# A change to a kernel

A Trainium2 kernel in raw Bass. Each change is traced through the code before it is run; then its result is given, and at the end why.

## The inputs

The reference program's inputs, by name, type and shape:

~~~text
x: float32 [8, 512, 256]
ctx_1024: float32 [8, 512, 256]
mask_Bx1xSxS2_ik1: int32 [8, 1, 512, 512]
mask_Bx1x1xS2_ff0: float32 [8, 1, 1, 512]
L0_xattn_Wv: float32 [256, 256]
L0_xattn_bv: float32 [256]
L0_xattn_Wk: float32 [256, 256]
L0_xattn_bk: float32 [256]
L0_xattn_Wq: float32 [256, 256]
L0_xattn_bq: float32 [256]
L0_xattn_Wo: float32 [256, 256]
L0_xattn_bo: float32 [256]
L0_ffn_W_router: float32 [256, 4]
L0_ffn_W1: float32 [4, 256, 1024]
L0_ffn_b1: float32 [4, 1024]
L0_ffn_Wo: float32 [1024, 256]
L0_ffn_bo: float32 [256]
L0_ffn_ln_gamma: float32 [256]
L0_ffn_ln_beta: float32 [256]
L1_xattn_ln_g: float32 [256]
L1_xattn_ln_b: float32 [256]
L1_xattn_w_in: float32 [1024, 256]
L1_xattn_wp_w1: float32 [128, 256]
L1_xattn_wp_b1: float32 [128]
L1_xattn_wp_ln_g: float32 [128]
L1_xattn_wp_ln_b: float32 [128]
L1_xattn_wp_w2: float32 [3, 128]
L1_xattn_wp_b2: float32 [3]
L1_xattn_w_out: float32 [256, 1024]
L1_xattn_b_out: float32 [256]
L1_ffn_gate_w: float32 [16, 256]
L1_ffn_up_w: float32 [16, 1024, 256]
L1_ffn_up_b: float32 [16, 1024]
L1_ffn_gw: float32 [16, 1024, 256]
L1_ffn_gb: float32 [16, 1024]
L1_ffn_down_w: float32 [16, 256, 1024]
L1_ffn_down_b: float32 [16, 256]
L1_ffn_sh_gate_w: float32 [512, 256]
L1_ffn_sh_up_w: float32 [512, 256]
L1_ffn_sh_down_w: float32 [256, 512]
L2_xattn_Wq: float32 [256, 256]
L2_xattn_bq: float32 [256]
L2_xattn_Wk: float32 [256, 256]
L2_xattn_bk: float32 [256]
L2_xattn_Wv: float32 [256, 256]
L2_xattn_bv: float32 [256]
L2_xattn_Wo: float32 [256, 256]
L2_xattn_bo: float32 [256]
L2_ffn_w1: float32 [256, 1024]
L2_ffn_b1: float32 [1024]
L2_ffn_w2: float32 [1024, 256]
L2_ffn_b2: float32 [256]
L3_xattn_Wq: float32 [256, 256]
L3_xattn_bq: float32 [256]
L3_xattn_Wkv: float32 [256, 512]
L3_xattn_bkv: float32 [512]
L3_xattn_Wp: float32 [256, 256]
L3_xattn_bp: float32 [256]
L3_ffn_Wg: float32 [256, 8]
L3_ffn_We: float32 [8, 256, 256]
L3_ffn_be: float32 [8, 256]
~~~

## The kernel

This version passes the check below. Parts that the changes do not touch are left out, as marked.

~~~python
from contextlib import ExitStack, contextmanager
import concourse.bass as bass
from concourse import mybir
from concourse.alu_op_type import AluOpType as ALU
ACT = mybir.ActivationFunctionType
F32 = mybir.dt.float32
BF16 = mybir.dt.bfloat16
F32R = mybir.dt.float32r
I32 = mybir.dt.int32
U32 = mybir.dt.uint32
AX_X = mybir.AxisListType.X
P = 128
B = 8
S = 512
D = 256
N_TOK = B * S
TB = S // P
NT = N_TOK // P
# ... lines 19 to 23 left out
def batch_loop(nc, count, sems, build_body):
    with nc.Fori(0, count) as b:
        with nc.Block() as block:
            build_body(block, b)
        for s in sems:
            nc.sync.sem_clear(s)
        nc.all_engine_barrier()
@contextmanager
def stage_semaphores(nc, prefix):
    taken = []
    with ExitStack() as held:
# ... lines 35 to 38 left out
        for s in taken:
            nc.sync.sem_clear(s)
        nc.all_engine_barrier()
def chained(eng, sem, base=0):
    count = [0]
    def link(ins):
        count[0] += 1
        ins.then_inc(sem, 1)
        eng.wait_ge(sem, base + count[0])
    link.count = lambda: count[0]
    return link
# ... lines 50 to 59 left out
    sb = lambda n, s, d=F32: ctx.enter_context(nc.sbuf_tensor(prefix + n, s, d))
# ... lines 61 to 75 left out
        last = nc.vector.bn_stats(f.stats[:, t, :], tile_of(t))
    link(last)
    for t in range(TB):
        last = nc.vector.bn_aggr(f.meanvar[:, t, :], f.stats[:, t, :])
    link(last)
    nc.vector.tensor_scalar(f.var[:], f.meanvar[:, :, 1], eps, None, ALU.add).then_inc(f.var_ready, 1)
def ln_apply(nc, dve, link, f, tile_of, done=1):
# ... lines 83 to 96 left out
def load_split(nc, prefix, items):
    MOST = 2048
    with ExitStack() as ctx:
# ... lines 100 to 106 left out
        with nc.Block() as block:
            @block.sync
            def _(sp):
                for n, (src, _, _) in enumerate(items):
# ... lines 111 to 114 left out
            def _(act):
                for n, (_, high, _) in enumerate(items):
# ... lines 117 to 119 left out
            def _(dve):
                for n, (_, high, low) in enumerate(items):
# ... lines 122 to 124 left out
def product(nc, out, pairs, start=True, stop=True, **kw):
    for n, ((wh, wl), (xh, xl)) in enumerate(pairs):
        nc.tensor.matmul(out, wh, xh, start=start and n == 0, stop=False, **kw)
        nc.tensor.matmul(out, wh, xl, start=False, stop=False, **kw)
        last = nc.tensor.matmul(out, wl, xh, start=False, stop=stop and n == len(pairs) - 1, **kw)
    return last
UNROLL = 2
def batches(eng, step):
    with eng.Fori(0, B // UNROLL) as i:
# ... lines 134 to 137 left out
        sb = lambda n, s, d=F32: ctx.enter_context(nc.sbuf_tensor(prefix + n, s, d))
# ... lines 139 to 190 left out
def moe_top2(nc, A, G):
    E = 8
    UNITS = TB * E // 2
    RING = 4
    with ExitStack() as ctx:
        sb = lambda n, s, d=F32: ctx.enter_context(nc.sbuf_tensor("m3_" + n, s, d))
        psum = lambda n, s, d=F32: ctx.enter_context(nc.psum_tensor("m3_" + n, s, d))
# ... lines 198 to 206 left out
        lower = sb("lower", [P, E, E])
# ... lines 208 to 214 left out
        logits_ready, shifted, exp_ready, y_ready, y_used, chain = (
            sem(n) for n in ("logits_ready", "shifted", "exp_ready", "y_ready", "y_used", "chain"))
        CHAINED = 12 + UNITS
# ... lines 218 to 223 left out
        lower_triangle(nc, lower, E, lower_set)
        with ExitStack() as tmp:
            both_parts(nc, tmp, G, "m3_", A["L3_ffn_be"].rearrange("e d -> (e d)"), be2, ones2)
        with nc.Block() as block:
# ... lines 228 to 257 left out
            def _(dve):
# ... lines 259 to 261 left out
                def step(b, u):
                    link = chained(dve, chain, b * CHAINED)
# ... lines 264 to 267 left out
                    nc.vector.tensor_tensor(gate[:], logits, mx[:].unsqueeze(2).to_broadcast([P, TB, E]),
# ... lines 269 to 272 left out
                    link(nc.vector.tensor_tensor(gate[:], ex[:], rz[:].unsqueeze(2).to_broadcast([P, TB, E]), ALU.mult))
                    rank_experts(nc, link, gate, rank, cmp, eq, lower, E)
# ... lines 275 to 277 left out
                    link(nc.vector.tensor_tensor(disp[:], picked[:], rtotal[:].unsqueeze(2).to_broadcast([P, TB, E]), ALU.mult))
# ... lines 279 to 290 left out
                    assert link.count() == CHAINED, link.count()
                batches(dve, step)
def both_parts(nc, ctx, G, prefix, vector, out2, ones2):
    n = vector.shape[0]
    sb = lambda name, s, d=F32: ctx.enter_context(nc.sbuf_tensor(prefix + name, s, d))
# ... lines 296 to 298 left out
    with nc.Block() as block:
# ... lines 300 to 303 left out
        def _(dve):
            link = chained(dve, step)
            link(nc.vector.memset(rest[:], 1.0))
            link(nc.vector.tensor_copy(ones2[:], rest[:, 0:1].to_broadcast([2, ones2.shape[1]])))
# ... lines 308 to 312 left out
def lower_triangle(nc, lower, E, lower_set):
    with nc.Block() as block:
        @block.gpsimd
        def _(pool):
            nc.gpsimd.memset(lower[:], 1.0).then_inc(lower_set, 1)
            pool.wait_ge(lower_set, 1)
            nc.gpsimd.affine_select(out=lower[:], in_=lower[:], compare_op=ALU.is_gt, fill=0.0, base=0,
                                    pattern=[[1, E], [-1, E]], channel_multiplier=0).then_inc(lower_set, 1)
            pool.wait_ge(lower_set, 2)
def rank_experts(nc, link, score, rank, cmp, eq, lower, E):
    for t in range(TB):
        rows = score[:, t, :].unsqueeze(1).to_broadcast([P, E, E])
        cols = score[:, t, :].unsqueeze(2).to_broadcast([P, E, E])
        nc.vector.tensor_tensor(cmp[:, t], rows, cols, ALU.is_gt)
        last = nc.vector.tensor_tensor(eq[:, t], rows, cols, ALU.is_equal)
    link(last)
    for t in range(TB):
        last = nc.vector.tensor_tensor(eq[:, t], eq[:, t], lower[:], ALU.mult)
# ... lines 331 to 333 left out
def moe_top1(nc, A, G):
    E, F = 4, 1024
# ... lines 336 to 338 left out
    with ExitStack() as ctx:
        sb = lambda n, s, d=F32: ctx.enter_context(nc.sbuf_tensor("m0_" + n, s, d))
        psum = lambda n, s, d=F32: ctx.enter_context(nc.psum_tensor("m0_" + n, s, d))
# ... lines 342 to 354 left out
        lower = sb("lower", [P, E, E])
# ... lines 356 to 370 left out
        h_free, parts_free, y_taken, y_stats_done, y_stats_seen, y_var_ready, y_std_ready, chain, tail_chain = (
            sem(n) for n in ("h_free", "parts_free", "y_taken", "y_stats_done", "y_stats_seen", "y_var_ready", "y_std_ready",
                             "chain", "tail_chain"))
        with ExitStack() as tmp:
            b1_whole = tmp.enter_context(nc.sbuf_tensor("m0_b1_whole", [ROWS, F], F32))
            b1_high = tmp.enter_context(nc.sbuf_tensor("m0_b1_high", [ROWS, F], F32R))
            with nc.Block() as block:
# ... lines 378 to 386 left out
                def _(dve):
                    link = chained(dve, chain)
# ... lines 389 to 395 left out
            nc.sync.sem_clear(chain)
            nc.all_engine_barrier()
        lower_triangle(nc, lower, E, consts_set)
        xe_h, xe_l = sb("xe_h", [P, E, KD, S], F32R), sb("xe_l", [P, E, KD, S], F32R)
        with nc.Block() as block:
# ... lines 401 to 416 left out
        CHAINED = 4
        TAIL = 6
        with nc.Block() as block:
            @block.tensor
            def _(pe):
# ... lines 422 to 444 left out
                def step(b, u):
# ... lines 446 to 458 left out
                    def output(m):
# ... lines 460 to 462 left out
                        for t in range(TB):
                            cols = slice(t * P, (t + 1) * P)
                            last = product(nc, psY[:, t, :], [((h_h[:, m % 2, cols], h_l[:, m % 2, cols]),
                                                               (wo_h[:, m, :], wo_l[:, m, :]))], start=(m == 0 and t % 2 == 0),
                                           stop=(m == MF - 1), skip_group_check=True)
# ... lines 468 to 510 left out
            def _(dve):
# ... lines 512 to 518 left out
                def route(n):
# ... lines 520 to 522 left out
                    link = chained(dve, chain, n * CHAINED)
                    rank_experts(nc, link, logits, rank, cmp, eq, lower, E)
                    assert link.count() == CHAINED, link.count()
# ... lines 526 to 540 left out
                def step(b, u):
# ... lines 542 to 561 left out
                    link = chained(dve, tail_chain, b * TAIL)
# ... lines 563 to 583 left out
                    link(nc.vector.tensor_tensor(y[:, u], y[:, u], gamma[:].unsqueeze(1).to_broadcast([P, TB, D]), ALU.mult))
                    tiles = G.X[:, bass.ds(b * TB, TB), :]
                    link(nc.vector.tensor_tensor(tiles, tiles, y[:, u], ALU.add))
                    assert link.count() == TAIL, link.count()
                batches(dve, step)
def pwl_ffn(nc, A, G):
# ... lines 590 to 595 left out
    with ExitStack() as ctx:
        sb = lambda n, s, d=F32: ctx.enter_context(nc.sbuf_tensor("p2_" + n, s, d))
        psum = lambda n, s, d=F32: ctx.enter_context(nc.psum_tensor("p2_" + n, s, d))
# ... lines 599 to 622 left out
        with nc.Block() as block:
# ... lines 624 to 629 left out
        with nc.Block() as block:
            @block.tensor
            def _(pe):
# ... lines 633 to 642 left out
                def step(b, u):
                    for m in range(MF):
# ... lines 645 to 652 left out
                        for t in range(TB):
                            out = psY[:, t, :]
                            if m == 0:
                                nc.tensor.matmul(out, ones2[:, 0:P], b2[:], start=(t % 2 == 0), stop=False, skip_group_check=True)
                            last = nc.tensor.matmul(out, h[:, m % 2, t * P:(t + 1) * P], w2[:, m, :], start=False,
                                                    stop=(m == MF - 1), skip_group_check=True)
# ... lines 659 to 710 left out
            def _(dve):
# ... lines 712 to 729 left out
                def tail(b):
# ... lines 731 to 733 left out
                    tiles = G.X[:, bass.ds(b * TB, TB), :]
# ... lines 735 to 770 left out
def attention_projections(nc, A, G, nm, q_dram, k_dram, v_dram, w, q_scale):
    STORES = 3 * KD * 16
    with ExitStack() as ctx:
        sb = lambda n, s, d=F32: ctx.enter_context(nc.sbuf_tensor(nm + n, s, d))
        psum = lambda n, s, d=F32: ctx.enter_context(nc.psum_tensor(nm + n, s, d))
# ... lines 776 to 795 left out
        with nc.Block() as block:
# ... lines 797 to 811 left out
        def rounds(eng, step):
            with eng.Fori(0, B // 2) as i:
                for u in range(2):
                    step(i * 2 + u, u, i)
        with nc.Block() as block:
            @block.sync
            def _(sp):
                sp.dma_start(cT[:, 0], ctxT[:, :, 0:S]).then_inc(cT_loaded[0], 16)
                def store_parts(third, parts, dram, stored, b, u):
                    sp.wait_ge(third, b + 1)
                    sp.sem_inc(seen, 1)
                    for n in range(3):
                        for k in range(KD):
                            heads = dram[n, bass.ds(b, 1), :, k * P // DH:(k + 1) * P // DH, :]
                            sp.dma_start(heads.rearrange("a d h t -> (a h) d t"), parts[:, u, n, k, :]).then_inc(stored[u], 16)
                def step(b, u, i):
                    sp.wait_ge(cT_low, b + 1)
                    sp.sem_inc(seen, 1)
                    sp.dma_start(cT[:, 1 - u], ctxT[:, :, bass.ds(((b + 1) % B) * S, S)]).then_inc(cT_loaded[1 - u], 16)
                    sp.wait_ge(v_taken, b + 2)
                    sp.sem_inc(seen, 1)
                    sp.dma_start(v_dram[bass.ds(b, 1)].rearrange("a t p c -> p (a t) c"), V[:, u].rearrange("p t h v -> p t (h v)")
# ... lines 834 to 899 left out
            def _(dve):
# ... lines 901 to 909 left out
                def step(b, u, i):
# ... lines 911 to 915 left out
                    nc.vector.tensor_tensor(V[:, u, :, :, 0:DH], psV[:].rearrange("p t (h d) -> p t h d", h=H),
                                            bv[:].rearrange("p (h d) -> p h d", h=H).unsqueeze(1).to_broadcast([P, TB, H, DH]),
# ... lines 918 to 927 left out
def attention(nc, A, G, nm, w, q_scale, hidden=None, added=None):
# ... lines 929 to 934 left out
    with ExitStack() as ctx:
# ... lines 936 to 940 left out
        sb = lambda n, s, d=F32: ctx.enter_context(nc.sbuf_tensor(nm + n, s, d))
        psum = lambda n, s, d=F32: ctx.enter_context(nc.psum_tensor(nm + n, s, d))
# ... lines 943 to 965 left out
        x_full, x_free, oT_ready, bias_added, chain, e0_ready = (
            sem(n) for n in ("x_full", "x_free", "oT_ready", "bias_added", "chain", "e0_ready"))
        turned_out = sem("turned_out")
        mask_loaded, mask_done, pool_chain = sem("mask_loaded"), sem("mask_done"), sem("pool_chain")
        sems = [a_ready, a_used, max_ready, s_ready, exp_done, head_done, pv_done, o_copied, oh_ready, on_ready, x_full,
                x_free, oT_ready, bias_added, chain, e0_ready, turned_out, mask_loaded, mask_done, pool_chain]
        load_weights(nc, [(wo[:], w.Wo.rearrange("(k p) d -> p k d", p=P)), (bo[:], bcast_row(w.bo))], loaded)
        def load_stacks(sp, par, g, count, b):
            heads = slice(g * GH, (g + count) * GH)
            for first, run in RUNS:
                part = Q_PARTS[first]
                for stack, src in ((qs, q_dram[part:part + 1, bass.ds(b, 1), :, heads, :].rearrange("r a d h t -> r (a d) (h t)")
                                    .to_broadcast([run, DH, count * GH * S])),
                                   (ks, k_dram[0:run, bass.ds(b, 1), :, heads, :].rearrange("r a d h t -> r (a d) (h t)"))):
                    sp.dma_start(stack[first * DH:(first + run) * DH, par, heads, :].rearrange("p h t -> p (h t)"), src
                                 ).then_inc(group_loaded[par][g], 16)
            if added is not None:
                src = added_dram[:, bass.ds(b * S, S)].unsqueeze(1).to_broadcast([3, count * GH, S])
                sp.dma_start(ks[mask_row:mask_row + 3, par, heads, :], src).then_inc(group_loaded[par][g], 16)
        def load_values(sp, par, b):
            sp.dma_start(V[:, par].rearrange("p t h v -> p t (h v)"),
                         v_dram[bass.ds(b, 1)].rearrange("a t p c -> p (a t) c")).then_inc(v_loaded[par], 16)
        if added is not None:
            madd, mparts, mrest = sb("madd", [B, S]), sb("mparts", [B, 3, S], BF16), sb("mrest", [B, S])
            with nc.Block() as block:
# ... lines 991 to 998 left out
                def _(dve):
                    link = chained(dve, chain)
                    dve.wait_ge(loaded, 16 * 3)
                    split_parts(nc, link, madd[:], [mparts[:, i, :] for i in range(3)], mrest[:]).then_inc(set_up, 1)
            nc.sync.sem_clear(chain)
            nc.sync.sem_clear(set_up)
            nc.all_engine_barrier()
        if hidden is not None:
            mask, maskT, score = hidden
            m_int = sb("m_int", [P, TB, S], I32)
# ... lines 1009 to 1016 left out
        def load_mask(sp, which, b):
            sp.dma_start(m_int[:], which[bass.ds(b, 1)].rearrange("a p t s -> p (a t) s")).then_inc(mask_loaded, 16)
        def mask_by_query(link, par):
            link(nc.gpsimd.tensor_scalar(hide_q[:, par], m_int[:], 0.0, HIDDEN, ALU.is_equal, ALU.mult))
            return least_maximum(link, par)
        def least_maximum(link, par):
# ... lines 1023 to 1026 left out
            link(nc.gpsimd.tensor_scalar(least[:, par], lower_half[:, :, 0], 0.0, HIDDEN, ALU.is_equal, ALU.mult))
            return nc.gpsimd.tensor_scalar(least[:, par], least[:, par], score, None, ALU.add)
        def mask_by_key(link, par):
            link(nc.gpsimd.tensor_scalar(is_hidden[:], m_int[:], 0.0, None, ALU.is_equal))
# ... lines 1031 to 1044 left out
        def program(block, i, body):
            steps_of_psX = uses_of(body)
            count = {(what, n): k for k, (_, what, n) in enumerate(steps_of_psX)}
# ... lines 1048 to 1054 left out
            def at(step, *whats):
                return [(what, n, k) for k, (s, what, n) in enumerate(steps_of_psX) if s == step and what in whats]
# ... lines 1057 to 1100 left out
            def _(pool):
                link = chained(pool, pool_chain)
# ... lines 1103 to 1115 left out
                for u in range(LONG):
# ... lines 1117 to 1120 left out
                    if hidden is not None:
                        pool.wait_ge(mask_loaded, 16 * (2 * u + 1))
                        pool.wait_ge(x_free, count[("sums", TB * u + TB - 1)] + 1)
# ... lines 1124 to 1131 left out
            def _(pe):
# ... lines 1133 to 1158 left out
                def values(t, kts):
                    u, h = t // H, t % H
                    for kt in kts:
# ... lines 1162 to 1167 left out
                        for q in range(TB):
                            last = nc.tensor.matmul(psO[q * VP:(q + 1) * VP, h % GH, :], V[:, u % PAIR, kt, h, :],
                                                    pT[:, t % 2, kt, q * P:(q + 1) * P], start=(kt == 0), stop=(kt == TB - 1),
                                                    skip_group_check=True)
# ... lines 1172 to 1219 left out
            def _(act):
                for t in range(steps):
# ... lines 1222 to 1248 left out
                    if t % GH == 1 and GH < t <= n_heads + 1:
                        g = t // GH - 1
                        act.wait_ge(pv_done, (g + 1) * GH)
                        if g > 0:
                            act.wait_ge(x_full, count[("heads", g - 1)] + 1)
# ... lines 1254 to 1266 left out
            def _(dve):
                link = chained(dve, chain)
                def split_maxima(n):
                    par, g = a_par(n // NG), n % NG
                    if hidden is not None:
                        link(nc.vector.tensor_tensor(mx[:, par, g], mx[:, par, g], least[:, par].unsqueeze(1).to_broadcast([P, GH, TB]), ALU.max))
                    link(nc.vector.tensor_scalar(nmx[:], mx[:, par, g].rearrange("p j q -> p q j"), -1.0, None, ALU.mult))
                    if n > 0:
                        dve.wait_ge(x_full, count[("max", n - 1)] + 1)
                    split_parts(nc, link, nmx[:], [nparts[:, :, r, :] for r in range(3)], nrest[:]).then_inc(max_ready, 1)
                    dve.wait_ge(max_ready, n + 1)
                def take_output(n, k):
# ... lines 1279 to 1282 left out
                    if hidden is not None:
                        dve.wait_ge(e0_ready, u + 1)
                        weight = e0_of(u)[:, g].unsqueeze(3).to_broadcast([P, GH, TB, VW])
# ... lines 1286 to 1291 left out
                    nc.vector.tensor_tensor(on[:].rearrange("p q (h d) -> p h q d", h=H)[:, heads], oraw[:, :, :, 0:DH],
                                            rden[:].unsqueeze(3).to_broadcast([P, GH, TB, DH]), ALU.mult).then_inc(on_ready, 1)
                def add_out(n, k):
# ... lines 1295 to 1297 left out
                    tiles = G.X[:, bass.ds((first + u) * TB + 2 * r, 2), :]
# ... lines 1299 to 1306 left out
                for t in range(steps):
# ... lines 1308 to 1311 left out
                    if t < n_heads:
# ... lines 1313 to 1316 left out
                        for half in range(2):
# ... lines 1318 to 1322 left out
                            else:
                                for j in range(2):
                                    q = 2 * half + j
                                    last = nc.vector.tensor_tensor_reduce(
                                        out=scored[:, j], in0=psA[:, n % 2, j, :], in1=hide_q[:, par, q, :], scale=1.0, scalar=HIDDEN,
                                        op0=ALU.add, op1=ALU.max, accum_out=mx[:, par, h // GH, h % GH, q:q + 1])
# ... lines 1329 to 1336 left out
        with nc.Block() as block:
            program(block, 0, body=False)
        for s in sems:
            nc.sync.sem_clear(s)
        nc.all_engine_barrier()
        batch_loop(nc, B // LONG, sems, lambda block, i: program(block, i, body=True))
        with nc.Block() as block:
# ... lines 1344 to 1367 left out
LD = 128
# ... lines 1369 to 1372 left out
        sb = lambda n, s, d=F32: ctx.enter_context(nc.sbuf_tensor("l1_" + n, s, d))
# ... lines 1374 to 1386 left out
def cosine_sums(nc, A, G, z_dram, gsum):
    with ExitStack() as ctx:
        sb = lambda n, s, d=F32: ctx.enter_context(nc.sbuf_tensor("l1s_" + n, s, d))
        psum = lambda n, s, d=F32: ctx.enter_context(nc.psum_tensor("l1s_" + n, s, d))
# ... lines 1391 to 1409 left out
        with nc.Block() as block:
# ... lines 1411 to 1416 left out
        def rounds(eng, step):
            with eng.Fori(0, B // 2) as i:
                for u in range(2):
                    step(i * 2 + u, u, i)
        with nc.Block() as block:
            @block.sync
            def _(sp):
                load = lambda b, s: sp.dma_start(cx[:, s], ctx_rows[bass.ds(b, 1)].rearrange("a p t d -> p (a t) d")).then_inc(cx_loaded[s], 16)
                load(0, 0)
                def step(b, u, i):
# ... lines 1427 to 1429 left out
                    for n in range(2):
                        sp.wait_ge(zT_ready[n], b + 2)
                        sp.sem_inc(set_up, 1)
                        sp.dma_start(z_dram[n].rearrange("(k p) t -> p k t", p=P)[:, :, bass.ds(b * S, S)], zT[:, n]).then_inc(z_stored[n], 16)
# ... lines 1434 to 1438 left out
            def _(pe):
                for m in range(KD):
                    nc.tensor.matmul(psG[:, m, 0:P], zeros[:], zeros[:], start=True, stop=False, skip_group_check=True)
                def step(b, u, i):
                    for n, (z, ready) in enumerate(((zk, zk_ready), (zq, zq_ready))):
# ... lines 1444 to 1449 left out
                    for m in range(KD):
                        half = slice(m * P, (m + 1) * P)
                        for out, z, rhs in ((psG[:, m, 0:D], zq, lambda t: zq[:, u, t, :]), (psG[:, m, D:D + 1], zq, lambda t: ones[:]),
                                            (psG[:, m, D + 1:D + 2], zk, lambda t: ones[:])):
                            for t in range(TB):
                                last = nc.tensor.matmul(out, z[:, u, t, half], rhs(t), start=False, stop=False, skip_group_check=True)
# ... lines 1456 to 1473 left out
            def _(pool):
                def step(b, u, i):
                    link = chained(pool, pool_chain, b * 2)
                    for z, x, ready, done in ((zk, nk, nk_ready, zk_ready), (zq, nq, nq_ready, zq_ready)):
                        pool.wait_ge(ready, b + 2)
                        pool.wait_ge(sums_ready, b + 1)
                        g, o = (v[:].unsqueeze(1).to_broadcast([P, TB, D]) for v in (lng, lnb))
# ... lines 1481 to 1484 left out
            def _(dve):
# ... lines 1486 to 1488 left out
                def moments(r, sources, b):
                    for n, source in enumerate(sources):
# ... lines 1491 to 1527 left out
def cosine_weights(nc, A, G, win, gsum, coef, wwh):
    with ExitStack() as ctx:
        sb = lambda n, s, d=F32: ctx.enter_context(nc.sbuf_tensor("l1w_" + n, s, d))
        psum = lambda n, s, d=F32: ctx.enter_context(nc.psum_tensor("l1w_" + n, s, d))
# ... lines 1532 to 1546 left out
        psC = psum("psC", [P, LH, LD])
        psM = psum("psM", [P, S])
        psN = psum("psN", [P, S])
        loaded, step, chain = sem("loaded"), sem("step"), sem("chain")
# ... lines 1551 to 1555 left out
        with nc.Block() as block:
            @block.tensor
            def _(pe):
# ... lines 1559 to 1571 left out
                for h in range(LH):
                    cols = slice(h * LD, (h + 1) * LD)
                    for k in range(KD):
                        last = nc.tensor.matmul(psC[:, h, :], wc[:, k, cols], u[:, k, cols], start=(k == 0), stop=(k == KD - 1))
# ... lines 1576 to 1599 left out
            def _(dve):
                link = chained(dve, chain)
# ... lines 1602 to 1605 left out
                nc.vector.tensor_tensor(wc[:].rearrange("p k (h d) -> p (k h) d", d=LD), w3,
                                        wmean[:].unsqueeze(2).to_broadcast([P, KD * LH, LD]), ALU.subtract).then_inc(to_pe, 1)
# ... lines 1608 to 1614 left out
                link(nc.vector.scalar_tensor_tensor(corr[:], psC[:], 1.0 / N_TOK, offdiag[:].unsqueeze(1).to_broadcast([P, LH, LD]),
# ... lines 1616 to 1646 left out
def cosine_apply(nc, A, G, z_dram, win, wout, bout, coef, wwh):
    KW = LD + 1
    UNITS = 2 * TB
    CHAINED = 11
    with ExitStack() as ctx:
        sb = lambda n, s, d=F32: ctx.enter_context(nc.sbuf_tensor("l1a_" + n, s, d))
        psum = lambda n, s, d=F32: ctx.enter_context(nc.psum_tensor("l1a_" + n, s, d))
# ... lines 1654 to 1670 left out
        f_in_psum, f_taken, stats_done, nsq_ready, norm_ready, rnorm_ready, chain = (
            [sem(n + "_k"), sem(n + "_q")] for n in ("f_in_psum", "f_taken", "stats_done", "nsq_ready", "norm_ready", "rnorm_ready", "chain"))
# ... lines 1673 to 1678 left out
        with nc.Block() as block:
# ... lines 1680 to 1694 left out
        def loop(eng, step):
            with eng.Fori(0, B) as b:
                step(b)
        with nc.Block() as block:
            @block.sync
            def _(sp):
                def load(n, b):
                    sp.dma_start(zT[:, n], z_dram[n].rearrange("(k p) t -> p k t", p=P)[:, :, bass.ds(b * S, S)]).then_inc(z_loaded[n], 16)
# ... lines 1703 to 1716 left out
            def _(pool):
                def step(b):
                    tiles = G.X[:, bass.ds(b * TB, TB), :]
                    nc.gpsimd.tensor_tensor(tiles, tiles, bout[:].unsqueeze(1).to_broadcast([P, TB, D]), ALU.add).then_inc(bias_added, 1)
# ... lines 1721 to 1842 left out
            def _(dve):
# ... lines 1844 to 1848 left out
                def norms(n, f, number):
                    link = chained(dve, chain[n], number * CHAINED)
# ... lines 1851 to 1872 left out
                    assert link.count() == CHAINED, link.count()
                def scaled(n, number):
# ... lines 1875 to 1877 left out
                    for t in range(TB):
                        f = (fk, fq)[n][:, t, :].rearrange("p (h d) -> p h d", h=LH)
                        last = nc.vector.tensor_tensor(f if n else kh[:, t, :, 0:LD], f, rnorm[:, n, t, :].unsqueeze(2).to_broadcast([P, LH, LD]),
# ... lines 1881 to 1893 left out
                def step(b):
# ... lines 1895 to 1913 left out
                    tiles = G.X[:, bass.ds(b * TB, TB), :].rearrange("p (c t) d -> p c (t d)", c=2)
# ... lines 1915 to 1918 left out
CE = 16
CAP = N_TOK // CE * 2
# ... lines 1921 to 1923 left out
SB = 4
def expert_choice(nc, A, G):
    assert CAP == P * SB
# ... lines 1927 to 1937 left out
def shared_expert(nc, A, G, rows_dram, sT_dram, x_dram):
    MF = SHF // P
    with ExitStack() as ctx:
        sb = lambda n, s, d=F32: ctx.enter_context(nc.sbuf_tensor("sh_" + n, s, d))
        psum = lambda n, s, d=F32: ctx.enter_context(nc.psum_tensor("sh_" + n, s, d))
# ... lines 1943 to 1963 left out
        of_batch = lambda dram, b: dram[bass.ds(b, 1)].rearrange("a p t d -> p (a t) d")
        with nc.Block() as block:
            @block.sync
            def _(sp):
# ... lines 1968 to 1971 left out
                def step(b, u):
# ... lines 1973 to 1976 left out
                    sp.dma_start(sT_dram[:, bass.ds(b * S, S)], scoreT[:]).then_inc(scoreT_stored, 16)
                    sp.wait_ge(y_taken, b + 2)
                    sp.dma_start(of_batch(x_b, b), G.X[:, bass.ds(b * TB, TB), :]).then_inc(x_stored, 16)
# ... lines 1980 to 1985 left out
            def _(pe):
                f.tensor_turn(pe, 0, first=True)
                def step(b, u):
                    pe.wait_ge(f.low_ready, b + 1)
                    def output(m):
# ... lines 1991 to 1993 left out
                        for t in range(TB):
                            cols = slice(t * P, (t + 1) * P)
                            last = product(nc, psY[:, t, :], [((h_h[:, m % 2, cols], h_l[:, m % 2, cols]), (wd_h[:, m, :], wd_l[:, m, :]))],
                                           start=(m == 0 and t % 2 == 0), stop=(m == MF - 1), skip_group_check=True)
# ... lines 1998 to 2054 left out
            def _(dve):
# ... lines 2056 to 2060 left out
                def step(b, u):
                    for m in range(MF):
                        n = b * MF + m
                        dve.wait_ge(up_in_psum, n + 1)
                        dve.wait_ge(sg_ready, n + 2)
                        nc.vector.tensor_tensor(h[:, m % 2, :], psU[:, m % 2, :], sg[:, m % 2, :], ALU.mult).then_inc(h_ready, 1)
                        dve.wait_ge(h_high, n + 1)
                        nc.vector.tensor_tensor(h_l[:, m % 2, :], h[:, m % 2, :], h_h[:, m % 2, :].bitcast(F32), ALU.subtract).then_inc(h_low, 1)
                        if m == 0:
                            dve.wait_ge(xn_stored, b * 16 + 16)
                            f.vector_norm(dve, b + 1, b + 1)
                        if m == 2:
                            f.vector_low(dve, b + 1, 1 - u)
                    dve.wait_ge(h_used, (b + 1) * MF + 2)
                    tiles = G.X[:, bass.ds(b * TB, TB), :]
                    nc.vector.tensor_tensor(tiles, tiles, psY[:], ALU.add).then_inc(y_taken, 1)
                batches(dve, step)
# ... lines 2078 to 2097 stand in the diff
        hot_p = sb("hot_p", [P, 2, CE, P], BF16)
        hot_j, numbers = sb("hot_j", [P, NT * CE, SB]), sb("numbers", [P, NT, CE, 2 * SB], BF16)
        zeros = sb("zeros", [P, P], BF16)
        token = sb("token", [P, CE, SB])
        psC, psS, psI = psum("psC", [P, S]), psum("psS", [P, NT, CE]), psum("psI", [P, CE, 2 * SB])
        loaded, iotas, set_up, chain = sem("loaded"), sem("iotas"), sem("set_up"), sem("chain")
        counted, summed = sem("counted"), sem("summed")
        slot_ready, slotT_ready, hot_ready, hot_used, index_ready = (sem(n) for n in ("slot_ready", "slotT_ready", "hot_ready", "hot_used", "index_ready"))
        with nc.Block() as block:
            @block.sync
            def _(sp):
                chunks = sT_dram.rearrange("e (c s) -> c e s", s=S)
                for c in range(CHUNKS):
                    sp.dma_start(s128[c * CE:(c + 1) * CE, :], chunks[c]).then_inc(loaded, 16)
                sp.dma_start(s16[:], sT_dram).then_inc(loaded, 16)
                sp.wait_ge(loaded, 16 * (CHUNKS + 1))
            @block.gpsimd
            def _(pool):
                nc.gpsimd.iota(same_i[:], [[-1, P]], base=P, channel_multiplier=1).then_inc(iotas, 1)
                nc.gpsimd.iota(iota_i[:], [[1, P]], base=0, channel_multiplier=0).then_inc(iotas, 1)
                nc.gpsimd.iota(part_i[:], [[0, 1]], base=0, channel_multiplier=1).then_inc(iotas, 1)
                pool.wait_ge(iotas, 3)
            @block.vector
            def _(dve):
# ... lines 2122 to 2128 stand in the diff
                nc.vector.tensor_copy(iota_p[:], iota_i[:])
                nc.vector.tensor_copy(iota_j[:], iota_i[:, 0:SB])
                nc.vector.tensor_copy(tile_f[:], iota_i[:, 0:NT])
# ... lines 2132 to 2155 stand in the diff
                link = chained(dve, chain)
                t = thr[0:CE, :].bitcast(F32)
                link(nc.vector.tensor_scalar(above[:], s16[:], t, 0.0, ALU.is_gt, ALU.add, accum_out=n_above[:]))
                nc.vector.tensor_scalar(room[:], n_above[:], -1.0, float(CAP), ALU.mult, ALU.add)
                link(nc.vector.tensor_scalar(equal[:], s16[:], t, None, ALU.is_equal))
                link(nc.vector.tensor_tensor_scan(rank[:], equal[:], equal[:], 0.0, ALU.add, ALU.max))
                link(nc.vector.scalar_tensor_tensor(equal[:], rank[:], room[:], equal[:], ALU.is_le, ALU.mult))
                link(nc.vector.tensor_tensor(above[:], above[:], equal[:], ALU.add))
                link(nc.vector.tensor_tensor_scan(rank[:], above[:], above[:], 0.0, ALU.add, ALU.max))
                link(nc.vector.scalar_tensor_tensor(rank[:], rank[:], 2.0 * CAP, above[:], ALU.subtract, ALU.mult))
                nc.vector.tensor_scalar(rank[:], rank[:], 2.0 * CAP - 1.0, None, ALU.add).then_inc(slot_ready, 1)
                dve.wait_ge(slotT_ready, 1)
                link(nc.vector.tensor_copy(slot_i[:], psS[:]))
                link(nc.vector.tensor_scalar(slot[:], slot_i[:], 2, None, ALU.logical_shift_right))
                nc.vector.tensor_copy(slot_p[:], slot[:])
                link(nc.vector.tensor_scalar(slot_i[:], slot_i[:], SB - 1, None, ALU.bitwise_and))
                link(nc.vector.tensor_copy(slot_j[:], slot_i[:]))
                link(nc.vector.tensor_tensor(hot_j[:], slot_j[:].rearrange("p n e -> p (n e)").unsqueeze(2).to_broadcast([P, NT * CE, SB]),
                                             iota_j[:].unsqueeze(1).to_broadcast([P, NT * CE, SB]), ALU.is_equal))
                hot = hot_j[:].rearrange("p (n e) j -> p n e j", e=CE)
                nc.vector.tensor_scalar(numbers[:, :, :, 0:SB], hot, part_f[:], None, ALU.mult)
                link(nc.vector.tensor_tensor(numbers[:, :, :, SB:], hot,
                                             tile_f[:].unsqueeze(2).unsqueeze(3).to_broadcast([P, NT, CE, SB]), ALU.mult))
            @block.tensor
            def _(pe):
                nc.tensor.matmul(psI[:].rearrange("p e j -> p (e j)"), zeros[:], zeros[:], start=True, stop=True)
                pe.wait_ge(slot_ready, 1)
                for c in range(NT):
                    last = nc.tensor.transpose(psS[:, c, :], rank[:, c * P:(c + 1) * P], G.ident[0:CE, 0:CE])
                last.then_inc(slotT_ready, 1)
# ... lines 2186 to 2209 stand in the diff
                nc.vector.tensor_scalar(token[:], psI[:, :, SB:], float(P), None, ALU.mult).then_inc(index_ready, 1)
                dve.wait_ge(index_ready, 1)
                nc.vector.tensor_tensor(index[:], token[:], psI[:, :, 0:SB], ALU.add).then_inc(index_ready, 1)
                dve.wait_ge(index_ready, 2)
def run_experts(nc, A, G, rows_dram, x_dram, index):
    MF = CF // P
    CHUNK = KD * CF // 2
    CHUNKS = 2 * KD + MF * D // CHUNK
    GATHER = 16 * SB
    with ExitStack() as ctx:
        sb = lambda n, s, d=F32: ctx.enter_context(nc.sbuf_tensor("ex_" + n, s, d))
        psum = lambda n, s, d=F32: ctx.enter_context(nc.psum_tensor("ex_" + n, s, d))
        sem = ctx.enter_context(stage_semaphores(nc, "ex_"))
        w_h, w_l = sb("w_h", [P, 2, CHUNKS, CHUNK], F32R), sb("w_l", [P, 2, CHUNKS, CHUNK], F32R)
        whole = G.X[:].rearrange("p n d -> p (n d)")[:, 0:CHUNKS * CHUNK].rearrange("p (c n) -> p c n", c=CHUNKS)
# ... lines 2225 to 2228 left out
        xT_h, xT_l = sb("xT_h", [P, 2, KD, CAP], F32R), sb("xT_l", [P, 2, KD, CAP], F32R)
        weight = sb("weight", [P, SB])
        sg, h = sb("sg", [P, 2, CAP]), sb("h", [P, 2, CAP])
        h_h, h_l = sb("h_h", [P, 2, CAP], F32R), sb("h_l", [P, 2, CAP], F32R)
        y = sb("y", [P, 2, SB, D])
        psT = psum("psT", [P, KD, CAP])
        psU, psG, psY = psum("psU", [P, 2, CAP]), psum("psG", [P, 2, CAP]), psum("psY", [P, SB, D])
# ... lines 2236 to 2246 left out
        def experts(eng, step):
            with eng.Fori(0, CE // 2) as i:
                for u in range(2):
                    step(i * 2 + u, u, i)
        def load_chunk(sp, e, c):
            if c < 2 * KD:
                name, k = ("L1_ffn_gw", "L1_ffn_up_w")[c // KD], c % KD
                src, dst = A[name][bass.ds(e, 1), k * P:(k + 1) * P, :].rearrange("a p f -> p (a f)"), whole[:, c, :]
            else:
                part = MF // 2
                lo = (c - 2 * KD) * part * P
                src = A["L1_ffn_down_w"][bass.ds(e, 1), lo:lo + part * P, :].rearrange("a (m p) d -> p (a m) d", p=P)
                dst = whole[:, c, :].rearrange("p (m d) -> p m d", d=D)
            sp.dma_start(dst, src).then_inc(w_loaded[c], 16)
        def load_bias(sp, e, s):
            src = A["L1_ffn_down_b"][bass.ds(e, 1), :].partition_broadcast(P).rearrange("p a d -> p (a d)")
            sp.dma_start(db[:, s, :], src).then_inc(db_loaded, 16)
        with nc.Block() as block:
# ... lines 2265 to 2284 left out
            def _(pool):
                def get(s):
                    for j in range(SB):
                        nc.gpsimd.indirect_dma_start(out=xg[:, s, j, :], out_offset=None, in_=rows_dram,
                                                     in_offset=bass.IndirectOffsetOnAxis(idx_get[:, s, j:j + 1], 0)).then_inc(gathered[s], 16)
# ... lines 2290 to 2292 left out
                def step(e, u, i):
                    pool.wait_ge(add_ready, e + 1)
                    pool.sem_inc(pool_seen, 1)
                    for j in range(SB):
                        pool.wait_ge(y_ready, e * SB + j + 1)
                        pool.sem_inc(pool_seen, 1)
                        nc.gpsimd.indirect_dma_start(out=x_dram, out_offset=bass.IndirectOffsetOnAxis(idx_add[:, u, j:j + 1], 0),
# ... lines 2300 to 2309 left out
            def _(pe):
# ... lines 2311 to 2328 left out
                def step(e, u, i):
                    for m in range(MF):
# ... lines 2331 to 2342 left out
                        for j in range(SB):
                            last = product(nc, psY[:, j, :], [((h_h[:, m % 2, j * P:(j + 1) * P], h_l[:, m % 2, j * P:(j + 1) * P]),
                                                               (w_h[:, u, c, down], w_l[:, u, c, down]))],
                                           start=(m == 0 and j % 2 == 0), stop=(m == MF - 1), skip_group_check=True)
# ... lines 2347 to 2382 left out
            def _(dve):
# ... lines 2384 to 2409 left out
                def step(e, u, i):
                    for m in range(MF):
# ... lines 2412 to 2418 left out
                        if m == 6:
                            dve.wait_ge(adds_done, e + 1)
                            nc.vector.tensor_copy(idx_add[:, u, :], index[:, bass.ds(e, 1), :].rearrange("p a j -> p (a j)")).then_inc(add_ready, 1)
                            dve.wait_ge(gathered[u], i * GATHER + GATHER)
                            nc.vector.tensor_copy(idx_get[:, u, :], index[:, bass.ds((e + 2) % CE, 1), :].rearrange("p a j -> p (a j)"))
                            nc.vector.tensor_copy(weight[:], xg[:, u, :, bass.ds(e + D, 1)].rearrange("p j a -> p (j a)")).then_inc(weight_ready, 1)
# ... lines 2425 to 2428 left out
                    nc.vector.tensor_tensor(y[:, u], psY[:], db[:, u, :].unsqueeze(1).to_broadcast([P, SB, D]), ALU.add).then_inc(y_taken, 1)
# ... lines 2430 to 2434 left out
def build_program(nc, A, out, stages):
    with ExitStack() as ctx:
        sb = lambda n, s, d=F32: ctx.enter_context(nc.sbuf_tensor(n, s, d))
        sem = lambda n: ctx.enter_context(nc.semaphore(n))
        G = Shared()
        G.X = sb("X", [P, NT, D])
# ... lines 2441 to 2446 left out
        with nc.Block() as block:
# ... lines 2448 to 2462 left out
        with nc.Block() as block:
# ... lines 2464 to 2499 left out
~~~

## The check

Each version is built for the chip and then run in the instruction-level simulator with its race detector on. The run must end, and the outputs must be finite and agree with the reference within bounds. A version can fail by a data race, a semaphore race, a deadlock, NaN or inf, wrong values, a read of memory that it has not written, or a refusal by the build. The simulator fills memory that was never written with NaN and refuses most reads of bytes that still belong to an earlier tile.

## Change 1, to the kernel above

~~~diff
--- before.py
+++ after.py
@@ -2078,20 +2078,20 @@
 def choose_tokens(nc, A, G, sT_dram, index):
     CHUNKS = P // CE
     BITS = 30
-    PASS = 2
     with ExitStack() as ctx:
         sb = lambda n, s, d=F32: ctx.enter_context(nc.sbuf_tensor("ch_" + n, s, d))
         psum = lambda n, s, d=F32: ctx.enter_context(nc.psum_tensor("ch_" + n, s, d))
         sem = ctx.enter_context(stage_semaphores(nc, "ch_"))
         s128, reached = sb("s128", [P, S]), sb("reached", [P, S])
         same_i, same = sb("same_i", [P, P], I32), sb("same", [P, P])
-        thr, bit, cand, keep = (sb(n, [P, 1], I32) for n in ("thr", "bit", "cand", "keep"))
-        count = sb("count", [P, 1])
+        thr = sb("thr", [P, 1], I32)
+        tries, bits, cand, keep = (sb(n, [P, 4], I32) for n in ("tries", "bits", "cand", "keep"))
+        count = sb("count", [P, 4])
         s16, above, equal, rank = (sb(n, [CE, N_TOK]) for n in ("s16", "above", "equal", "rank"))
         n_above, room = sb("n_above", [CE, 1]), sb("room", [CE, 1])
         slot = sb("slot", [P, NT, CE], I32)
         slot_i = sb("slot_i", [P, NT, CE], I32)
-        slot_p, slot_j = sb("slot_p", [P, NT, CE], BF16), sb("slot_j", [P, NT, CE], BF16)
+        slot_p, slot_j = sb("slot_p", [P, NT, CE]), sb("slot_j", [P, NT, CE], BF16)
         iota_i, iota_p, iota_j = sb("iota_i", [P, P], I32), sb("iota_p", [P, P], BF16), sb("iota_j", [P, SB], BF16)
         part_i, part_f = sb("part_i", [P, 1], I32), sb("part_f", [P, 1])
         tile_f = sb("tile_f", [P, NT])
@@ -2122,7 +2122,10 @@
                 link = chained(dve, chain)
                 nc.vector.memset(thr[:], 0)
                 nc.vector.memset(zeros[:], 0.0)
-                nc.vector.memset(bit[:], 1 << (BITS - 1))
+                upper, lower = 1 << (BITS - 1), 1 << (BITS - 2)
+                for n, (tried, brought) in enumerate(((lower, lower), (upper | lower, lower), (upper, lower), (upper, upper))):
+                    nc.vector.memset(tries[:, n:n + 1], tried)
+                    nc.vector.memset(bits[:, n:n + 1], brought)
                 dve.wait_ge(iotas, 3)
                 link(nc.vector.tensor_scalar(same_i[:], same_i[:], CE - 1, None, ALU.bitwise_and))
                 link(nc.vector.tensor_scalar(same[:], same_i[:], 0.0, None, ALU.is_equal))
@@ -2132,24 +2135,32 @@
                 link(nc.vector.tensor_copy(part_f[:], part_i[:]))
         nc.sync.sem_clear(chain)
         nc.all_engine_barrier()
-        def bit_body(block, i):
+        CHAINED = 5
+        with nc.Block() as block:
             @block.vector
             def _(dve):
-                link = chained(dve, chain)
-                for n in range(PASS):
-                    link(nc.vector.tensor_tensor(cand[:], thr[:], bit[:], ALU.bitwise_or))
-                    nc.vector.tensor_scalar(reached[:], s128[:], cand[:].bitcast(F32), 0.0, ALU.is_ge, ALU.add,
-                                            accum_out=count[:]).then_inc(counted, 1)
-                    dve.wait_ge(summed, n + 1)
-                    link(nc.vector.scalar_tensor_tensor(keep[:], psC[:, 0:1], float(CAP), bit[:], ALU.is_ge, ALU.mult))
-                    nc.vector.tensor_tensor(thr[:], thr[:], keep[:], ALU.bitwise_or)
-                    link(nc.vector.tensor_scalar(bit[:], bit[:], 1, None, ALU.logical_shift_right))
+                with dve.Fori(0, BITS // 2) as i:
+                    link = chained(dve, chain, i * CHAINED)
+                    link(nc.vector.tensor_tensor(cand[:], tries[:], thr[:].to_broadcast([P, 4]), ALU.bitwise_or))
+                    for n in range(3):
+                        last = nc.vector.tensor_scalar(reached[:], s128[:], cand[:, n:n + 1].bitcast(F32), 0.0, ALU.is_ge, ALU.add,
+                                                       accum_out=count[:, n:n + 1])
+                    last.then_inc(counted, 1)
+                    dve.wait_ge(summed, i + 1)
+                    link(nc.vector.scalar_tensor_tensor(keep[:], psC[:, 0:4], float(CAP), bits[:], ALU.is_ge, ALU.mult))
+                    nc.vector.tensor_scalar(bits[:], bits[:], 2, None, ALU.logical_shift_right)
+                    link(nc.vector.tensor_tensor(keep[:, 0:2], keep[:, 0:2], keep[:, 2:4], ALU.bitwise_xor))
+                    link(nc.vector.tensor_tensor(keep[:, 0:1], keep[:, 0:1], keep[:, 1:2], ALU.bitwise_xor))
+                    nc.vector.tensor_tensor(thr[:], thr[:], keep[:, 0:1], ALU.bitwise_or)
+                    link(nc.vector.tensor_scalar(tries[:], tries[:], 2, None, ALU.logical_shift_right))
             @block.tensor
             def _(pe):
-                for n in range(PASS):
-                    pe.wait_ge(counted, n + 1)
-                    nc.tensor.matmul(psC[:, 0:1], same[:], count[:], start=True, stop=True).then_inc(summed, 1)
-        batch_loop(nc, BITS // PASS, [chain, counted, summed], bit_body)
+                with pe.Fori(0, BITS // 2) as i:
+                    pe.wait_ge(counted, i + 1)
+                    nc.tensor.matmul(psC[:, 0:3], same[:], count[:, 0:3], start=True, stop=True)
+                    nc.tensor.matmul(psC[:, 3:4], same[:], count[:, 2:3], start=True, stop=True).then_inc(summed, 1)
+        nc.sync.sem_clear(chain)
+        nc.all_engine_barrier()
         with nc.Block() as block:
             @block.vector
             def _(dve):
@@ -2186,24 +2197,26 @@
         nc.sync.sem_clear(chain)
         nc.all_engine_barrier()
         ROUND = 4
-        def place_body(block, i):
+        with nc.Block() as block:
             @block.vector
             def _(dve):
-                for n in range(ROUND):
-                    if n >= 2:
-                        dve.wait_ge(hot_used, n - 1)
-                    where = slot_p[:, bass.ds(i * ROUND + n, 1), :].rearrange("p a e -> p (a e)").unsqueeze(2).to_broadcast([P, CE, P])
-                    nc.vector.tensor_tensor(hot_p[:, n % 2], where, iota_p[:].unsqueeze(1).to_broadcast([P, CE, P]),
-                                            ALU.is_equal).then_inc(hot_ready, 1)
+                dve.sem_inc(hot_used, 2)
+                with dve.Fori(0, NT // ROUND) as i:
+                    for n in range(ROUND):
+                        dve.wait_ge(hot_used, i * ROUND + n + 1)
+                        for e in range(CE):
+                            where = slot_p[:, bass.ds(i * ROUND + n, 1), e:e + 1].rearrange("p a e -> p (a e)")
+                            last = nc.vector.tensor_scalar(hot_p[:, n % 2, e], iota_p[:], where, None, ALU.is_equal)
+                        last.then_inc(hot_ready, 1)
             @block.tensor
             def _(pe):
-                for n in range(ROUND):
-                    pe.wait_ge(hot_ready, n + 1)
-                    for e in range(CE):
-                        last = nc.tensor.matmul(psI[:, e, :], hot_p[:, n % 2, e, :], numbers[:, i * ROUND + n, e, :],
-                                                start=False, stop=False, skip_group_check=True)
-                    last.then_inc(hot_used, 1)
-        batch_loop(nc, NT // ROUND, [hot_ready, hot_used], place_body)
+                with pe.Fori(0, NT // ROUND) as i:
+                    for n in range(ROUND):
+                        pe.wait_ge(hot_ready, i * ROUND + n + 1)
+                        for e in range(CE):
+                            last = nc.tensor.matmul(psI[:, e, :], hot_p[:, n % 2, e, :], numbers[:, i * ROUND + n, e, :],
+                                                    start=False, stop=False, skip_group_check=True)
+                        last.then_inc(hot_used, 1)
         with nc.Block() as block:
             @block.vector
             def _(dve):
~~~

### Trace

1. Hunks in order.
 - Allocation: `PASS` and `bit` go. `thr` stays [P, 1]; `tries, bits, cand, keep` are [P, 4] I32; `count` is [P, 4]; `slot_p` becomes F32.
 - Setup: `memset(bit)` becomes eight column memsets of `tries` and `bits`.
 - Search: `batch_loop` becomes one Block with `Fori(0, 15)` on vector and tensor. It touches `chain`, `counted`, `summed`, `reached`, and psC columns 0:4. A `sem_clear(chain)` and barrier follow.
 - Placement: `batch_loop` becomes one Block with `Fori(0, 8)` on both engines. It touches `hot_ready`, `hot_used`, `hot_p`, `slot_p`, psI. Each slot is filled by 16 `tensor_scalar` calls.

2. Space: `slot_p` goes from 32·16·2 = 1024 to 2048 bytes per partition, and the small tiles add tens of bytes. The growth is small.

3. Setup values. upper = 2^29, lower = 2^28. `tries` = {2^28, 3·2^28, 2^29, 2^29} and `bits` = {2^28, 2^28, 2^28, 2^29}. All are exact in fp32 and below 2^31. Four columns are written in each, before the DVE links that follow, so no column is unwritten at the first read.

4. Does the two-bit decision agree with two one-bit decisions? With k0, k1, k2 for lower, both, upper, `keep` = {k0·L, k1·L, k2·L, k2·U}. The first xor gives {k0L^k2L, k1L^k2U}; the second gives k0L^k2L^k1L^k2U. The count does not rise with the threshold. If k2 = 1 then k0 = 1, and the result is k1L|U. If k2 = 0 then k1 = 0, and the result is k0L. Both are right. The multiply acts only on single powers of two, exact on the fp32 ALU; the xor and or stay on raw bits.

5. Trips: 15, each shifting by 2. Trip 0 handles bits 29 and 28; trip 7 handles 15 and 14; trip 14, after 28 positions, has U = 2 and L = 1. All 30 bits are covered. `tries[1]` is 3 at the end, also right.

6. Count the links: `cand`, `keep`, xor of two, xor of one, `tries` shift. That is 5 = `CHAINED`. Trip 0 waits 1 to 5, trip 7 waits 36 to 40, trip 14 waits 71 to 75. The unlinked `bits` shift is followed by a linked xor, and the unlinked `thr` update by the linked `tries` shift. The Vector queue is strict FIFO by the Trainium skill's TensorE page, and the later link covers each before its next reader. `keep[:, 0:1]` is linked before `thr` reads it.

7. Do the three counts race? `cand` is linked before them. Each writes its own `count` column, and the third increments `counted`. PE waits i + 1. All three overwrite `reached` with no wait between them. Nothing reads `reached`, and the Trainium skill's VectorE page describes the pipe emptying before the next op starts, while its stale case concerns a read after a write. No consumer depends on the order of these junk writes. A detector stricter about same-engine overwrites is a small remaining doubt.

8. Across trips: PE reads `count`, then the second matmul increments `summed`. MATMULs complete in program order, so value i + 1 also covers the first matmul. DVE rewrites `cand` and `count` only after `wait_ge(summed, i + 1)`. PE overwrites psC only after the next `counted`, which follows the linked read of psC. Neither a bank conflict nor a WAR remains. `counted` and `summed` end at 15 with one producer each.

9. Does the second `start=True` spoil psC[:, 0:3]? By the PSUM page of the Trainium skill it clears bits, not data, and nothing accumulates later. The kernel also has `psC[:, h, :]` groups that share a bank, each starting at k == 0, read whole afterwards. All four columns read by `keep` are written; `count[:, 3]` is never read.

10. Operands: `psC[:, 0:4]` is the single PSUM input, and `bits` is in SBUF. `thr[:].to_broadcast([P, 4])` is a broadcast read. `cand[:, n:n + 1].bitcast(F32)` is a [P, 1] scalar as before. The matmul has fp32 on both sides, as before, and 3 or 1 columns.

11. `sem_clear(chain)` comes after the Block in which DVE waited for 75. The next Block starts its links from 0 after the barrier. `counted` and `summed` are not used again in the printed code, so leaving them uncleared has no reader.

12. Placement semaphores. `dve.sem_inc(hot_used, 2)` runs first. Step k = 4i + n waits for k + 1. Step 0 waits 1 and step 1 waits 2, both met by the seed. Step 2 waits 3, needing PE step 0; step 16 waits 17, needing PE step 14; step 31 waits 32, needing PE step 29. That is exactly reuse of slot n % 2 (ROUND is even, so parity matches k). PE waits k + 1 on `hot_ready`, incremented by the sixteenth compare. Could the seed and a PE increment race? PE cannot increment before `hot_ready`, which DVE signals only after its seed. No wait is ambiguous and no cycle appears.

13. Placement values: for token tile k and expert e, `hot_p[:, n % 2, e]` is [P, P], comparing `iota_p` (0..127) with scalar `slot_p[p, k, e]`. Selected tokens hold 0..127. Others hold 1023 >> 2 = 255 and match nothing. 0 and 1 are exact in BF16. This is the same matrix as the earlier broadcast. All 16 slices precede `last`.

14. Is the scalar operand legal? `slot_p` is F32, [P, 1] after the rearrange, at a register-held offset. The VectorE page allows a [P, 1] operand of any dtype. The Trainium skill does not say whether the builder takes a register offset for a pointer scalar; the printed code has register offsets on tensor operands only. That is a doubt, not a finding.

15. The removed `batch_loop` took a barrier with it, between PE's last matmuls and the read of psI in the following Block. Nothing waits for `hot_used` 33 or 34. Is a Block end enough? In the earlier version `hot_used`'s last increments were likewise awaited by nobody, and `sem_clear` followed the Block end at once, ahead of the barrier. That version passed the semaphore checks, which points to a Block end that waits for engine completion. The inference is strong though indirect. Engines cannot reach the final Block before both loops end.

16. The search loses its barriers too, but steps 6 to 8 give each access a semaphore. psI was zeroed in the earlier Block, and its accumulation still uses `start=False` without any new start in that bank.

17. Weighing: no certain fault appears. The riskiest access is the psI read after the placement Block, closed by the Block end as argued in step 15; next come the register-offset scalar and the repeated `reached` writes. The forecast is a pass.

Verdict before the run: it passes the check (chance of passing: 80 in 100).

### Result

The version failed with a data race.

~~~text
RaceCondition: Single-core race (core 0)
WRITE(ch_reached) without proper synchronization with prior op WRITE(ch_reached) which is DVE instruction #4084, but this WRITE is only synchronized with DVE instructions through #4083.
Prior Instruction I-11915 : DVE TensorScalarPtr wait:S[ch_chain]>=R[DVE_tmp_11912] out=[dt.float32@ch_reached_set:[[512, 128], [1, 512]], dt.float32@ch_count_set:[[4, 128], [1, 1]]] in=[dt.float32@ch_s128_set:[[512, 128], [1, 512]], dt.float32@ch_cand_set:[[4, 128], [1, 1]], 0] op0=AluOpType.is_ge reverse0=False op1=AluOpType.add reverse1=False apply_transpose=False is_tensor_scalar_addr=False is_scalar_tensor_tensor=False is_tensor_tensor_scan=False negate_second_output=False 
Current Instruction I-11916 : DVE TensorScalarPtr out=[dt.float32@ch_reached_set:[[512, 128], [1, 512]], dt.float32@ch_count_set+1:[[4, 128], [1, 1]]] in=[dt.float32@ch_s128_set:[[512, 128], [1, 512]], dt.float32@ch_cand_set+1:[[4, 128], [1, 1]], 0] op0=AluOpType.is_ge reverse0=False op1=AluOpType.add reverse1=False apply_transpose=False is_tensor_scalar_addr=False is_scalar_tensor_tensor=False is_tensor_tensor_scan=False negate_second_output=False 
~~~

## Trying a fix

The message sets WRITE(ch_reached) of I-11916 against WRITE(ch_reached) of DVE #4084, I-11915, and says that I-11916 is synchronized only through #4083. Their outputs `ch_count_set` and `ch_count_set+1` identify the n = 0 and n = 1 compares. I-11915 waits on `ch_chain` for the `cand` link; I-11916 has no wait, yet overwrites all 512 columns of `reached`. The change's `for n in range(3)` loop set this off; n = 2 repeats it. Step 7 dismissed these writes because nothing reads them. The old code waited for `summed` between compares. Each earlier compare must finish before the next starts. Linking n = 0 and n = 1 supplies that without enlarging `reached`; the third is covered by `counted` and `summed`. Links per trip become 5 + 2 = 7. The placement compares write separate `hot_p` slices.

~~~diff
--- before.py
+++ after.py
@@ -2136,5 +2136,5 @@
         nc.sync.sem_clear(chain)
         nc.all_engine_barrier()
-        CHAINED = 5
+        CHAINED = 7
         with nc.Block() as block:
             @block.vector
@@ -2146,4 +2146,6 @@
                         last = nc.vector.tensor_scalar(reached[:], s128[:], cand[:, n:n + 1].bitcast(F32), 0.0, ALU.is_ge, ALU.add,
                                                        accum_out=count[:, n:n + 1])
+                        if n < 2:
+                            link(last)
                     last.then_inc(counted, 1)
                     dve.wait_ge(summed, i + 1)
~~~

Each second and third write of `reached` now follows a wait on `chain` for the one before, and the next trip starts after `summed`. The count is seven links a trip, 1 to 7 first and 99 to 105 last, so base and waits agree, with no space added. The remaining risk is a fault hidden behind this one in the placement loop: the seeded `hot_used`, the register-offset scalar, or the missing barrier. These look sound, so a pass is likely. Chance of passing: 86 in 100.

The patched version passed the check.

The pass confirms that ordering the three writes of `reached` removes the race, and that 7 links a trip agree with `CHAINED`; the patched version was not run on a chip. It cures the fault by real waits, and gives up issuing the three compares without a wait between them. "Each earlier compare must finish before the next starts" holds only while they share `reached`: a separate slice for each would also do. No other printed place needs the mend.

## Why change 1 failed

The deciding rule comes from the message: between two Vector writes to the same bytes there must be a wait or an explicit drain that covers the first one's completion, even where nobody reads the bytes. It does not carry over to TensorE matmuls on one row tile: `product` sends its matmuls to one `out` with no wait between them, and the kernel with it passes. Before the change each count wrote `reached[:]` once, and `dve.wait_ge(summed, n + 1)` stood before the next.

On a chip (not run) the numbers would likely be unharmed: no printed line reads `reached`, the sums go to separate columns, and each call writes its own. The VectorE page describes a drain before the next op; the stale accesses that it measures there are reads.

The trace in hindsight. Step 7 went wrong. It found the place, "All three overwrite `reached` with no wait between them", then closed it with "No consumer depends on the order of these junk writes". The absence of a reader settles the values, not the order of the writes. It did name the detector's view of same-engine overwrites as a doubt, but called it small. Step 16 is false for the same reason: its "steps 6 to 8 give each access a semaphore" does not hold for the three writes of `reached`. Step 17 then ranked those writes below the psI read and the register-offset scalar, and they were the fault. The drain that step 7 leaned on comes with a warning in the VectorE page that it is no visibility fence.

Neighbouring passing loops show the contrast: those that write `cmp[:, t]` and `eq[:, t]` leave out the link where the outputs of successive `t` are disjoint.

Step 6 rests completion of unlinked ops on strict FIFO, which is the engine's queue order; no reported fault lies there. Step 15 infers Block-end completion indirectly; the patched version keeps those placement lines and passed, which supports it in the simulator only. The register-offset scalar doubted in step 14 is also kept and passed.

To carry over. When one Vector instruction becomes several unlinked ones, list every output, the discarded elementwise result beside `accum_out` included, and check that those bytes are disjoint or separated by a wait or an explicit drain. That nobody reads a scratch buffer does not order its writes for the race detector.
